# A change to a kernel

A Trainium2 kernel in raw Bass for eight cores. Each change is traced through the code before it is run; then its result is given, and at the end why.

## The inputs

From the reference program:

~~~python
kernel_name = 'mk_hybrid_d1_jaxref_r8_ac3e63'
~~~

The reference program's inputs, by name, type and shape, before any split over the cores:

~~~text
L0_attn_a_x: float32 [16, 512, 128]
L0_attn_a_qkv_w: float32 [128, 384]
L0_attn_a_qkv_b: float32 [384]
L0_attn_a_out_w: float32 [128, 128]
L0_attn_a_out_b: float32 [128]
L0_attn_b_qkv_w: float32 [128, 384]
L0_attn_b_qkv_b: float32 [384]
L0_attn_b_out_w: float32 [128, 128]
L0_attn_b_out_b: float32 [128]
L0_ffn_ln_gamma: float32 [128]
L0_ffn_ln_beta: float32 [128]
L0_ffn_fc1_q: int32 [128, 512]
L0_ffn_fc1_scales: float32 [1, 512]
L0_ffn_fc1_bias: float32 [512]
L0_ffn_fc2_q: int32 [512, 128]
L0_ffn_fc2_scales: float32 [4, 128]
L0_ffn_fc2_bias: float32 [128]
~~~

## The kernel

This version passes the check below. Parts that the changes do not touch are left out, as marked.

~~~python
from contextlib import ExitStack
import concourse.bass as bass
from concourse import mybir
from concourse.alu_op_type import AluOpType as ALU
F32 = mybir.dt.float32
BF16 = mybir.dt.bfloat16
I32 = mybir.dt.int32
ACT = mybir.ActivationFunctionType
AX_X = mybir.AxisListType.X
P = 128
CORES = 8
BATCH, TOK, D = 16, 512, 128
SEQS = BATCH // CORES
HEADS, HD = 16, 8
ROT = HD // 2
FF = 512
LAYERS = 2
ITEMS = LAYERS * SEQS
HALVES = 2 * ITEMS
R = TOK // P
HR = R // 2
HT = TOK // 2
FC = FF // P
GROUPS = 4 * HALVES
STEPS = 4 * GROUPS
TERMS = 8
MAX_TERM = TERMS - 1
MAX_PARTS = 4
MAX_ROWS = 4 * MAX_PARTS
VCOLS = 32
SCALE = HD ** -0.5
EPS = 1e-5
PAIRS_SWAPPED = [p ^ ROT for p in range(32)]
VEC_RING, ACT_RING, PBUF = 3, 4, 4
ROPE_ON_VECTOR = (0,)
SUM_ON_VECTOR = (0, 1)
SPLIT_ON_VECTOR = (0, 1)
LOADS = ((0, 2), (2, 4), (4, 8))
PICKED = (0,)
PICKS = LOADS[0][1]
WARM_UP = (11, 29)
PART_DMAS = 5
LAG, GAP = 10, 10
MAX_T, O_T = 4.6, 2.85
PV_T = 1.75
V_FIRST = 3.2
BEFORE = {"ln_stat": -1, "ln_in": 1, "x_t": 1.5, "qk": 3.5, "swap": 5.5, "rope": 5.5, "rope_sum": 6.55,
          "split_hi": 9.5, "split_rest": 9.6, "first_parts": 7.7, "split_mid": 10.5, "split_lo": 12.1,
          "other_parts": 12, "stack": 13, "v": 4.5}
BY_ITEM = ("first_parts", "other_parts", "stack")
SECOND_SEQUENCE = (4, 14)
BEHIND = {"x_biased": -6, "attn_t": 2.5, "out": 4, "ln_post": 5.5, "h_t": 8.5, "fc1": 10.5, "fc1_b": 11.5,
          "silu": 11.5, "silu_b": 12.6, "x2_base": 13.5, "fc2": 13.5, "next": 17.5}
SOON = (1, 3)
BEHIND_SOON = {"x_biased": -6, "attn_t": 2, "out": 3, "ln_post": 4, "h_t": 6.5, "fc1": 7.5, "fc1_b": 8.7, "silu": 9.5,
               "silu_b": 10.5, "x2_base": 7, "fc2": 11.5, "next": 12.5}
BEFORE_SOON = {"ln_stat": -0.9, "ln_in": 0.9, "x_t": 3, "qk": 4.2, "swap": 5, "rope": 6.2, "rope_sum": 6.25,
               "split_hi": 9, "split_rest": 9.6, "first_parts": 7.5, "split_mid": 10.6, "split_lo": 11.1,
               "other_parts": 11.5, "stack": 12.5, "v": 10}
def max_step(m):
    return m + (GAP if m >= STEPS // 2 else 0)
def exp_step(e):
    return max_step(e) + LAG
def schedule():
    jobs = []
    def at(time, kind, *index):
        jobs.append((time, len(jobs), (kind,) + index))
    def before(time, kind, u):
        if kind not in BY_ITEM:
            at(time, kind, u)
        elif u % 2:
            at(time, kind, u // 2)
    def gather(time, item):
        for pair in range(PICKS if item in PICKED else 0):
            for side in (1, 0):
                at(time + pair, "pick", item, pair, side)
    at(-50, "warm_up", 0)
    for n, kind in enumerate(BEFORE):
        for u in range(2):
            before(n - 40 if kind != "v" else V_FIRST + u, kind, u)
        if kind == "x_t":
            at(n - 40, "pick_tables")
        if kind == "qk":
            at(n - 40, "warm_up", 1)
    at(-2, "prepare")
    gather(-0.1, 0)
    for m in range(STEPS):
        at(max_step(m) + 0.3, "max", m)
        at(exp_step(m), "exp", m)
        at(exp_step(m) + PV_T, "pv", m)
    for n in range(GROUPS):
        last = 4 * n + 3
        at(max_step(last) + 0.35, "split_max", n)
        at(max_step(last) + MAX_T, "max_t", n)
        at(exp_step(last) + PV_T + 0.05, "o_copy", n)
        at(exp_step(last) + O_T, "o_t", n)
    starts = {2 + n: SECOND_SEQUENCE[n] for n in range(2)}
    for u in range(HALVES):
        t = exp_step(16 * u + 15) + O_T
        behind = BEHIND_SOON if u in SOON else BEHIND
        for kind, dt in behind.items():
            if kind in ("fc1", "silu"):
                at(t + dt + 0.1, kind, u, 0)
            elif kind in ("fc1_b", "silu_b"):
                at(t + dt + 0.1, kind[:-2], u, 1)
            elif kind == "fc2" and u == HALVES - 2:
                at(exp_step(STEPS - 1) + O_T + BEHIND["out"] + 0.2, kind, u)
            elif kind != "next":
                at(t + dt + 0.1, kind, u)
        if u + 4 < HALVES:
            starts[u + 4] = t + behind["next"]
        else:
            at(t + BEHIND["next"] + 10, "store", u)
    for u, t in starts.items():
        for kind, dt in (BEFORE_SOON if u - 4 in SOON else BEFORE).items():
            before(t + dt + 0.1, kind, u)
            if kind == "other_parts" and u % 2:
                gather(t + dt + 0.2, u // 2)
    return [job for _, _, job in sorted(jobs)]
JOBS = schedule()
def places(uses):
    return {use: n for n, use in enumerate(use for job in JOBS for use in uses(job))}
VEC = places(lambda job: [job + (0,), job + (1,)] if job[0] == "max" else
             [job] if job[0] in ("v", "o_t", "out", "fc2") or job[0] == "pick" and job[3] == 0 else [])
ACTQ = places(lambda job: [job + (0,), job + (1,)] if job[0] == "exp" else
              [job] if job[0] in ("x_t", "qk", "max_t", "attn_t", "h_t", "fc1") or job[0] == "pick" and job[3] == 1 else [])
def term_slots(side, n):
    return slice(n, MAX_TERM, 3) if side else slice(3 * n, min(3 * n + 3, MAX_TERM))
def half_of(u):
    item, h = divmod(u, 2)
    return item, item % SEQS, item // SEQS, h
def spread(ap, n):
    return ap.unsqueeze(1).broadcast_to([ap.shape[0], n, ap.shape[1]])
def hybrid_layers(nc, x, w_attn, b_qk, b_v, b_out, gamma, beta, fc1_q, fc1_s, fc1_b, fc2_q, fc2_s, fc2_b,
                  cos_t, sin_t, ident_t, max_row_t, out):
    with ExitStack() as ctx:
        def sb(name, shape, dt=F32):
            return ctx.enter_context(nc.sbuf_tensor(name, shape, dt))
        def ps(name, shape, dt=F32):
            return ctx.enter_context(nc.psum_tensor(name, shape, dt))
        def sem(name):
            return ctx.enter_context(nc.semaphore(name))
        qk_dram = nc.dram_tensor("qk_dram", (2, P, TERMS, TOK), BF16, kind="Internal").ap()
# ... lines 144 to 154 left out
        beta_sb = sb("beta_sb", [P, 1])
        q1_int = sb("q1_int", [P, FF], I32)
        q2_int = sb("q2_int", [P, FC, D], I32)
        s1 = sb("s1", [P, FF])
        s2 = sb("s2", [P, FC, D])
        w1 = sb("w1", [P, FF])
        w2 = sb("w2", [P, FC, D])
        fc1_bias = sb("fc1_bias", [P, FC])
        fc2_bias = sb("fc2_bias", [P, D])
        fc2_bias_half = sb("fc2_bias_half", [P, D])
        neg_half = sb("neg_half", [P, HR])
        fill = sb("fill", [P, 2, HT], BF16)
# ... lines 167 to 181 left out
        q_stack, k_stack = [[stack[:, side] for stack in qk_stack] for side in range(2)]
        v_sb = [sb(f"v_sb{i}", [P, R, HEADS, VCOLS]) for i in range(2)]
        neg_max = sb("neg_max", [P, 2, HR, 2, 2])
        max_parts = sb("max_parts", [P, 2, HR, 2, MAX_PARTS, 2], BF16)
# ... lines 186 to 215 left out
        picker_ready = sem("picker_ready")
        v_cleared = sem("v_cleared")
        pool_setup = sem("pool_setup")
        fill_ready = sem("fill_ready")
        fill_written = sem("fill_written")
        ident_bf_ready = sem("ident_bf_ready")
        ffn_weights = sem("ffn_weights")
        vec_filled = sem("vec_filled")
        vec_read = sem("vec_read")
# ... lines 225 to 251 left out
        N_CONST, N_TABLES = 10, 3
        def x_half(seq, h):
            return x_all[:, seq, HR * h:HR * h + HR, :]
        def flat(ap):
            return ap.rearrange("p r d -> p (r d)")
        def x_ready(eng, u):
            _, seq, layer, _ = half_of(u)
            if layer == 0:
                eng.wait_ge(x_loaded[seq], 16)
            else:
                eng.wait_ge(vec_read, VEC["fc2", u - 4] + 1)
        def loads(i, item):
            gathered = i < len(LOADS) and LOADS[i][0] < PICKS
            return sum(not (gathered and n in PICKED) for n in range(item + 1))
        def stack_free(eng, item):
            if item >= 2:
                eng.wait_ge(act_filled, ACTQ["exp", 32 * (item - 1) - 1, 1] + 1)
        def part(u, n):
            return parts[:, :, n, HT * (u % 2):HT * (u % 2) + HT]
        def rope(eng, u):
            h = u % 2
            cols = slice(HT * h, HT * h + HT)
            if u == 0:
                eng.wait_ge(tables_loaded, 16 * N_TABLES)
            eng.wait_ge(act_read, ACTQ["qk", u] + 1)
            if u >= 2:
                eng.wait_ge(rope_sum[h], u // 2)
            eng.tensor_tensor(rope_a[:, h], lin[:, h], spread(cos_sb[:, cols], 2), ALU.mult).then_inc(rope_products[h], 1)
            eng.wait_ge(swapped_ready, u + 1)
            eng.tensor_tensor(rope_b[:, h], swapped[:, h], spread(sin_sb[:, cols], 2), ALU.mult)\
                .then_inc(rope_products[h], 1)
        def rope_add(eng, u):
            h = u % 2
            eng.wait_ge(rope_products[h], 2 * (u // 2) + 2)
            if u >= 2:
                eng.wait_ge(qk_split[h], 3 * (u // 2))
            eng.tensor_tensor(rotated[:, h], rope_a[:, h], rope_b[:, h], ALU.add).then_inc(rope_sum[h], 1)
        def split_rest(eng, u):
            h = u % 2
            eng.wait_ge(qk_hi[h], u // 2 + 1)
            eng.tensor_tensor(rest[:, h], rotated[:, h], part(u, 0), ALU.subtract).then_inc(qk_split[h], 1)
        def split_lo(eng, u):
            h = u % 2
            eng.wait_ge(qk_split[h], 3 * (u // 2) + 2)
            eng.tensor_tensor(part(u, 2), rest[:, h], part(u, 1), ALU.subtract).then_inc(qk_split[h], 1)
        @block.sync
        def _(sp):
            def query_part_out(n, t, m):
                sp.dma_start(qk_dram[0, :, t:t + m, :], parts[:, 0, n:n + 1].to_broadcast([P, m, TOK]))\
                    .then_inc(parts_written, 16)
            def first_parts_out(item):
                if item:
                    for i, loaded in enumerate(k_loaded):
                        sp.wait_ge(loaded, 16 * loads(i, item - 1))
                    for i, loaded in enumerate(q_loaded):
                        sp.wait_ge(loaded, 16 * loads(i, item - 1))
                for hi in qk_hi:
                    sp.wait_ge(hi, item + 1)
                query_part_out(0, 0, 3)
                sp.dma_start(qk_dram[1, :, 6, :], parts[:, 1, 0]).then_inc(parts_written, 16)
            def other_parts_out(item):
                for split in qk_split:
                    sp.wait_ge(split, 3 * item + 2)
                query_part_out(1, 3, 3)
                for split in qk_split:
                    sp.wait_ge(split, 3 * item + 3)
                sp.dma_start(qk_dram[1, :, 0:6, :].rearrange("p (o n) t -> p o (n t)", o=2),
                             parts[:, 1].rearrange("p n t -> p (n t)").unsqueeze(1).broadcast_to([P, 2, 3 * TOK]))\
                    .then_inc(parts_written, 16)
                query_part_out(2, 6, 1)
            def stack_in(item):
# ... lines 323 to 325 left out
                sp.wait_ge(parts_written, 16 * PART_DMAS * (item + 1))
                src = qk_dram.rearrange("w (p s d) t n -> (s d t) w p n", s=2, d=HD)
                stack = qk_stack[item % 2]
                low, high = slice(0, HT), slice(HT, TOK)
                picked = PICKS if item in PICKED else 0
                for i, (first, end) in enumerate(LOADS):
                    if first < picked:
# ... lines 333 to 353 left out
            for dst, src in (
                (out_bias[:, :, :].rearrange("p l n -> p (l n)"), b_out.to_broadcast([P, LAYERS * D])),
                (q1_int[:, :], fc1_q), (s1[:, :], fc1_s.to_broadcast([P, FF])),
                (q2_int[:, :, :], fc2_q.rearrange("(c p) n -> p c n", p=P)),
                (s2[:, :, :].rearrange("p c n -> p (c n)"), fc2_s.to_broadcast([P, FF])),
                (fc1_bias[:, :], fc1_b), (fc2_bias[:, :], fc2_b.to_broadcast([P, D])),
                (gamma_sb[:, :], gamma), (beta_sb[:, :], beta),
            ):
                sp.dma_start(dst, src).then_inc(const_loaded, 16)
            for job in JOBS:
                kind, u = job[0], job[1] if len(job) > 1 else None
                if kind == "first_parts":
                    first_parts_out(u)
# ... lines 367 to 376 left out
        def _(pe):
            def vec_slot(job):
                n = VEC[job]
                if n >= VEC_RING:
                    pe.wait_ge(vec_read, n + 1 - VEC_RING)
                return vec_bank[n % VEC_RING]
            def act_slot(use):
                n = ACTQ[use]
                if n >= ACT_RING:
                    pe.wait_ge(act_read, n + 1 - ACT_RING)
                return act_bank[n % ACT_RING]
            def transpose_half(dst, src):
                for r in range(HR):
                    mm = nc.tensor.transpose(dst[:, r * P:(r + 1) * P], src[:, r, :], ident[:, :])
                return mm
            def score_max(m):
                item, qt, a, g = m // 32, 2 * (m // 16 % 2) + m // 2 % 2, m % 2, m // 4 % 4
                for i, (first, _) in enumerate(LOADS):
                    if m % 32 == 2 * first and not (item in PICKED and first < PICKS):
                        pe.wait_ge(k_loaded[i], 16 * loads(i, item))
                        pe.wait_ge(q_loaded[i], 16 * loads(i, item))
                if m % 32 == 16:
                    pe.wait_ge(q_loaded[len(LOADS)], 16 * (item + 1))
                if item in PICKED and m % 32 < PICKS:
                    pe.wait_ge(act_read, ACTQ["pick", item, m % 32, 1] + 1)
                    pe.wait_ge(vec_read, VEC["pick", item, m % 32, 0] + 1)
                for s in range(2):
                    rows = slice(64 * s, 64 * s + 64)
                    nc.tensor.matmul(vec_slot(("max", m, s))[:, :], q_stack[item % 2][rows, 2 * g + a, qt * P:(qt + 1) * P],
                                     k_stack[item % 2][rows, 2 * g + a, :], start=True, stop=True).then_inc(vec_filled, 1)
            def score_exp(e):
                item, h, g, kc, n = e // 32, e // 16 % 2, e // 4 % 4, e % 4, e // 4
                if kc == 0:
                    pe.wait_ge(rows_loaded[n % 2], 16 * (n // 2 + 1))
                banks = [act_slot(("exp", e, s)) for s in range(2)]
                for a in range(2):
                    for s in range(2):
                        rows = slice(64 * s, 64 * s + 64)
                        mm = nc.tensor.matmul(banks[s][:, a * HT:(a + 1) * HT],
                                              k_stack[item % 2][rows, 2 * g + a, kc * P:(kc + 1) * P],
                                              q_stack[item % 2][rows, 2 * g + a, h * HT:(h + 1) * HT],
                                              start=True, stop=True)
                        if a == 1:
                            mm.then_inc(act_filled, 1)
            def weighted_sum(e):
                item, g, kc, n = e // 32, e // 4 % 4, e % 4, e // 4
                if e % 32 == 0:
                    pe.wait_ge(vec_read, VEC["v", 2 * item + 1] + 1)
                if kc == 0 and n:
                    pe.wait_ge(o_copied, n)
                pe.wait_ge(act_read, ACTQ["exp", e, 1] + 1)
                for a in range(2):
                    for s in range(2):
                        j = 2 * a + s
                        mm = nc.tensor.matmul(o_bank[32 * j:32 * j + 32, 0:HT], v_sb[item % 2][:, kc, 4 * g + j, :],
                                              probs[:, e % PBUF, s, a, :], start=kc == 0, stop=kc == R - 1)
                mm.then_inc(pv_done, 1)
            for job in JOBS:
                kind, u = job[0], job[1] if len(job) > 1 else None
                if kind == "warm_up":
                    pe.wait_ge(fill_ready, 2)
                    if u:
                        pe.wait_ge(act_read, ACTQ["qk", 1] + 1)
                    for _ in range(WARM_UP[u]):
                        nc.tensor.matmul(o_bank[:, :], fill[:, 0, 0:P], fill[:, :, :].rearrange("p s n -> p (s n)"),
                                         start=True, stop=True)
                elif kind == "pick":
                    _, item, pair, side = job
                    if job == ("pick", PICKED[0], 0, 1):
                        pe.wait_ge(picker_ready, 6)
                    for split in qk_split:
                        pe.wait_ge(split, 3 * (item + 1))
                    bank = act_slot(job) if side else vec_slot(job)
                    for n in range(3):
                        mm = nc.tensor.matmul(bank[:, :], picker[:, side, n, pair].rearrange("p a t -> p (a t)"),
                                              parts[:, side, n, :], start=n == 0, stop=n == 2)
                    mm.then_inc(act_filled if side else vec_filled, 1)
                elif kind == "max":
                    score_max(u)
                elif kind == "exp":
                    score_exp(u)
                elif kind == "pv":
                    weighted_sum(u)
                elif kind == "max_t":
                    if u == 0:
                        pe.wait_ge(ident_bf_ready, 1)
                    pe.wait_ge(max_split, 4 * (u + 1))
                    bank = act_slot(job)[:, 0:HT // 2].bitcast(BF16)
                    for r in range(HR):
# ... lines 466 to 468 left out
                elif kind == "o_t":
                    pe.wait_ge(o_copied, u + 1)
                    bank = vec_slot(job)
                    for r in range(HR):
# ... lines 473 to 475 left out
                elif kind == "x_t":
                    if u == 0:
                        pe.wait_ge(ident_loaded, 16)
                    pe.wait_ge(xn_ready, u + 1)
                    transpose_half(act_slot(job), xn[:, u % 2]).then_inc(act_filled, 1)
                elif kind == "qk":
                    item, _, layer, h = half_of(u)
                    if item == 0:
                        pe.wait_ge(w_loaded, 48)
                    elif item == SEQS:
                        pe.wait_ge(const_loaded, 16 * N_CONST)
                    pe.wait_ge(act_read, ACTQ["x_t", u] + 1)
                    bank = act_slot(job)
                    for i in range(2):
# ... lines 490 to 500 left out
                elif kind == "attn_t":
                    pe.wait_ge(vec_read, VEC["o_t", 4 * u + 3] + 1)
                    transpose_half(act_slot(job), attn[:, u % 2]).then_inc(act_filled, 1)
                elif kind == "out":
                    _, _, layer, _ = half_of(u)
                    pe.wait_ge(act_read, ACTQ["attn_t", u] + 1)
                    bank = vec_slot(job)
                    for r in range(HR):
# ... lines 509 to 511 left out
                elif kind == "h_t":
                    pe.wait_ge(hn_ready, u + 1)
                    transpose_half(act_slot(job), hn[:, u % 2]).then_inc(act_filled, 1)
                elif kind == "fc1":
                    if u == 0:
                        pe.wait_ge(ffn_weights, 4)
                    pe.wait_ge(act_read, ACTQ["h_t", u] + 1)
                    bank = act_slot(job)
                    for i in range(2):
                        c = 2 * job[2] + i
                        mm = nc.tensor.matmul(bank[:, i * HT:(i + 1) * HT], w1[:, c * P:(c + 1) * P], hT[:, u % 2, :],
                                              start=True, stop=True)
                    mm.then_inc(act_filled, 1)
                elif kind == "fc2":
                    pe.wait_ge(silu_done, 2 * (u + 1))
                    bank = vec_slot(job)
                    for r in range(HR):
                        for c in range(FC):
                            mm = nc.tensor.matmul(bank[:, r * P:(r + 1) * P], act_sb[:, u % 2, c, r * P:(r + 1) * P],
                                                  w2[:, c, :], start=c == 0, stop=c == FC - 1)
                    mm.then_inc(vec_filled, 1)
        @block.scalar
        def _(act):
            for job in JOBS:
                kind, u = job[0], job[1] if len(job) > 1 else None
                if job in ACTQ:
                    act.wait_ge(act_filled, ACTQ[job] + 1)
# ... lines 539 to 583 left out
                    nc.scalar.activation(k_stack[item % 2][:, pair, :], act_bank[ACTQ[job] % ACT_RING][:, :], ACT.Identity,
                                         bias=max_row[:, 0:1]).then_inc(act_read, 1)
                elif kind == "split_hi":
                    if u >= 2 and u // 2 - 1 in PICKED:
                        act.wait_ge(act_filled, ACTQ["pick", u // 2 - 1, PICKS - 1, 1] + 1)
                        act.wait_ge(vec_filled, VEC["pick", u // 2 - 1, PICKS - 1, 0] + 1)
                    if u >= 2:
                        act.wait_ge(parts_written, 16 * PART_DMAS * (u // 2))
                    act.wait_ge(rope_sum[u % 2], u // 2 + 1)
                    nc.scalar.copy(part(u, 0), rotated[:, u % 2]).then_inc(qk_hi[u % 2], 1)
                elif kind == "attn_t":
                    if u >= 2:
                        act.wait_ge(vec_filled, VEC["out", u - 2] + 1)
                    nc.scalar.copy(attnT[:, u % 2, :], act_bank[ACTQ[job] % ACT_RING][:, 0:HT]).then_inc(act_read, 1)
                elif kind == "h_t":
                    if u == 0:
                        act.wait_ge(const_loaded, 16 * N_CONST)
                    if u >= 2:
                        act.wait_ge(act_filled, ACTQ["fc1", u - 2, 1] + 1)
                    nc.scalar.activation(hT[:, u % 2, :], act_bank[ACTQ[job] % ACT_RING][:, 0:HT], ACT.Identity,
                                         bias=beta_sb[:, 0:1], scale=gamma_sb[:, 0:1]).then_inc(act_read, 1)
                elif kind == "fc1":
                    pair = slice(2 * job[2], 2 * job[2] + 2)
                    if u:
                        act.wait_ge(silu_done, 2 * (u - 1) + job[2] + 1)
                    bank = act_bank[ACTQ[job] % ACT_RING]
                    for i in range(2):
                        c = 2 * job[2] + i
                        ev = nc.scalar.activation(fc1_y[:, c, :], bank[:, i * HT:(i + 1) * HT], ACT.Identity,
                                                  bias=fc1_bias[:, c:c + 1])
                    ev.then_inc(act_read, 1)
                    act.wait_ge(act_read, ACTQ[job] + 1)
                    nc.scalar.activation(fc1_t[:, pair, :], fc1_y[:, pair, :], ACT.Tanh, scale=0.5).then_inc(tanh_done, 1)
        @block.vector
        def _(dve):
            nc.vector.memset(fill[:, 0, :], 0.0).then_inc(fill_ready, 1)
            nc.vector.memset(fill[:, 1, :], 1.0).then_inc(fill_ready, 1)
            def ln_stats(stats, mean_var, src, u, stat):
                for r in range(HR):
                    st = nc.vector.bn_stats(stats[:, u % 2, r, :], src[:, r, :])
                st.then_inc(stat, 1)
                dve.wait_ge(stat, 2 * u + 1)
                for r in range(HR):
                    ag = nc.vector.bn_aggr(mean_var[:, u % 2, r, :], stats[:, u % 2, r, :])
                ag.then_inc(stat, 1)
            for job in JOBS:
                kind, u = job[0], job[1] if len(job) > 1 else None
                bank = None
                if job in VEC:
                    dve.wait_ge(vec_filled, VEC[job] + 1)
                    bank = vec_bank[VEC[job] % VEC_RING]
                if kind == "max":
                    n, qt, a = u // 4, u // 2 % 2, u % 2
                    if u % 4 == 0 and n >= 2:
                        dve.wait_ge(max_split, 4 * (n - 1))
                    for s in range(2):
                        place = VEC["max", u, s]
                        dve.wait_ge(vec_filled, place + 1)
                        nc.vector.tensor_reduce(neg_max[:, n % 2, qt, s:s + 1, a], vec_bank[place % VEC_RING][:, :], AX_X,
                                                ALU.max, negate=True).then_inc(vec_read, 1)
                elif kind == "pick" and job[3] == 0:
                    _, item, pair, _ = job
                    stack_free(dve, item)
                    nc.vector.tensor_copy(q_stack[item % 2][:, pair, :], bank[:, :]).then_inc(vec_read, 1)
                elif kind == "pick_tables":
                    dve.wait_ge(ident_loaded, 16)
                    dve.wait_ge(picker_cleared, 1)
                    for side in range(2):
                        for n in range(3):
                            dst = picker[:, side, n, :, :, term_slots(side, n)]
                            nc.vector.tensor_copy(dst, ident[:, 0:PICKS * P // TERMS].rearrange("p (a w) -> p a w", a=PICKS)
                                                  .unsqueeze(3).broadcast_to(list(dst.shape))).then_inc(picker_ready, 1)
                elif kind == "v":
                    item, _, layer, h = half_of(u)
                    if u == 0:
                        dve.wait_ge(v_cleared, 4)
                        dve.wait_ge(w_loaded, 48)
                    if item >= 2:
                        dve.wait_ge(pv_done, 32 * (item - 1))
                    for r in range(HR):
                        ev = nc.vector.tensor_tensor(
                            v_sb[item % 2][:, HR * h + r, :, 0:HD],
                            bank[:, r * P:(r + 1) * P].rearrange("p (m d) -> p m d", d=HD),
                            v_bias[:, layer, :].rearrange("p (m d) -> p m d", d=HD), ALU.add)
                    ev.then_inc(vec_read, 1)
                elif kind == "o_t":
                    half, g = divmod(u, 4)
                    rows = bank[:, 0:HT].rearrange("p (r j c) -> p r j c", r=HR, c=VCOLS)
                    if g == 0 and half >= 2:
                        dve.wait_ge(act_filled, ACTQ["attn_t", half - 2] + 1)
                    nc.vector.reciprocal(l_inv[:, u % 2], rows[:, :, :, HD]).then_inc(l_inverted, 1)
                    dve.wait_ge(l_inverted, u + 1)
                    nc.vector.tensor_tensor(
                        attn[:, half % 2, :, 32 * g:32 * g + 32].rearrange("p r (j d) -> p r j d", d=HD),
                        rows[:, :, :, 0:HD], l_inv[:, u % 2].unsqueeze(3).broadcast_to([P, HR, 4, HD]), ALU.mult)\
                        .then_inc(vec_read, 1)
                elif kind == "out":
                    dve.wait_ge(x_biased_done, u + 1)
                    if u >= 2:
                        dve.wait_ge(x2_base_done, 3 * (u - 1))
                    nc.vector.tensor_tensor(flat(x1[:, u % 2]), bank[:, 0:HT], flat(x_biased[:, u % 2]), ALU.add)\
                        .then_inc(vec_read, 1)
                    dve.wait_ge(vec_read, VEC[job] + 1)
                    ln_stats(stats_post, mv_post, x1[:, u % 2], u, ln_post_stat)
                elif kind == "ln_post":
                    dve.wait_ge(ln_post_rstd, 4 * u + 2)
                    if u >= 2:
                        dve.wait_ge(act_filled, ACTQ["h_t", u - 2] + 1)
                    for r in range(HR):
                        nm = nc.vector.tensor_scalar(hn[:, u % 2, r, :], x1[:, u % 2, r, :], mv_post[:, u % 2, r, 0:1],
                                                     rstd_post[:, u % 2, 1, r:r + 1], ALU.subtract, ALU.mult)
                    nm.then_inc(hn_ready, 1)
                elif kind == "silu":
                    i = job[2]
                    pair = slice(2 * i, 2 * i + 2)
                    dve.wait_ge(tanh_done, 2 * u + i + 1)
                    if i == 0 and u >= 2:
                        dve.wait_ge(vec_filled, VEC["fc2", u - 2] + 1)
                    nc.vector.scalar_tensor_tensor(
                        out=act_sb[:, u % 2, pair, :].rearrange("p c n -> p (c n)"),
                        in0=fc1_t[:, pair, :].rearrange("p c n -> p (c n)"), scalar=1.0,
                        in1=fc1_y[:, pair, :].rearrange("p c n -> p (c n)"),
                        op0=ALU.add, op1=ALU.mult).then_inc(silu_done, 1)
                elif kind == "fc2":
                    _, seq, _, h = half_of(u)
                    dve.wait_ge(x2_base_done, 3 * (u + 1))
                    nc.vector.tensor_tensor(flat(x_half(seq, h)), bank[:, 0:HT], flat(x2_base[:, u % 2]), ALU.add)\
                        .then_inc(vec_read, 1)
                elif kind == "ln_stat":
                    _, seq, _, h = half_of(u)
                    x_ready(dve, u)
                    if u >= 2:
                        dve.wait_ge(xn_ready, u - 1)
                    ln_stats(stats_in, mv_in, x_half(seq, h), u, ln_in_stat)
                elif kind == "ln_in":
                    _, seq, _, h = half_of(u)
                    dve.wait_ge(ln_in_rstd, 2 * (u + 1))
                    if u >= 2:
                        dve.wait_ge(act_filled, ACTQ["x_t", u - 2] + 1)
                    for r in range(HR):
                        nm = nc.vector.tensor_scalar(xn[:, u % 2, r, :], x_all[:, seq, HR * h + r, :],
                                                     mv_in[:, u % 2, r, 0:1], rstd_in[:, u % 2, r:r + 1],
                                                     ALU.subtract, ALU.mult)
                    nm.then_inc(xn_ready, 1)
                elif kind == "swap":
                    h = u % 2
                    dve.wait_ge(act_read, ACTQ["qk", u] + 1)
                    if u >= 2:
                        dve.wait_ge(rope_products[h], 2 * (u // 2))
                    nc.vector.stream_shuffle(swapped[:, h].rearrange("p w t -> p (w t)"),
                                             lin[:, h].rearrange("p w t -> p (w t)"), PAIRS_SWAPPED)\
                        .then_inc(swapped_ready, 1)
                elif kind == "split_mid":
                    h = u % 2
                    dve.wait_ge(qk_split[h], 3 * (u // 2) + 1)
                    nc.vector.tensor_copy(part(u, 1), rest[:, h]).then_inc(qk_split[h], 1)
                elif kind == "rope" and u in ROPE_ON_VECTOR:
                    rope(nc.vector, u)
                elif kind == "rope_sum" and u in SUM_ON_VECTOR:
                    rope_add(nc.vector, u)
                elif kind == "split_rest" and u in SPLIT_ON_VECTOR:
                    split_rest(nc.vector, u)
                elif kind == "split_lo" and u in SPLIT_ON_VECTOR:
                    split_lo(nc.vector, u)
                elif kind == "prepare":
                    dve.wait_ge(ident_loaded, 16)
                    nc.vector.tensor_copy(ident_bf[:, :], ident[:, :]).then_inc(ident_bf_ready, 1)
        @block.gpsimd
        def _(pool):
            nc.gpsimd.memset(neg_half[:, :], -0.5).then_inc(pool_setup, 1)
            nc.gpsimd.memset(picker[:, :, :, :, :, :], 0.0).then_inc(picker_cleared, 1)
            for i in range(2):
                nc.gpsimd.memset(max_parts[:, i, :, :, MAX_PARTS - 1, :], 0.0).then_inc(pool_setup, 1)
            pool.wait_ge(pool_setup, 3)
            def clear_v():
                for i in range(2):
                    nc.gpsimd.memset(v_sb[i][:, :, :, :], 0.0).then_inc(v_cleared, 1)
                pool.wait_ge(v_cleared, 2)
                for i in range(2):
                    nc.gpsimd.memset(v_sb[i][:, :, :, HD:HD + 1], 1.0).then_inc(v_cleared, 1)
            for job in JOBS:
                kind, u = job[0], job[1] if len(job) > 1 else None
                if kind == "ln_stat":
                    pool.wait_ge(ln_in_stat, 2 * (u + 1))
                    if u >= 2:
                        pool.wait_ge(xn_ready, u - 1)
                    nc.gpsimd.tensor_scalar(var_in[:, u % 2], mv_in[:, u % 2, :, 1], EPS, None, ALU.add)\
                        .then_inc(ln_in_rstd, 1)
                    pool.wait_ge(ln_in_rstd, 2 * u + 1)
                    nc.gpsimd.tensor_tensor(rstd_in[:, u % 2], var_in[:, u % 2], neg_half[:, :], ALU.pow)\
                        .then_inc(ln_in_rstd, 1)
                    if u == 1:
                        clear_v()
                elif kind == "rope" and u not in ROPE_ON_VECTOR:
                    rope(nc.gpsimd, u)
                elif kind == "rope_sum" and u not in SUM_ON_VECTOR:
                    rope_add(nc.gpsimd, u)
                elif kind == "split_rest" and u not in SPLIT_ON_VECTOR:
                    split_rest(nc.gpsimd, u)
                elif kind == "split_lo" and u not in SPLIT_ON_VECTOR:
                    split_lo(nc.gpsimd, u)
                elif kind == "prepare":
                    pool.wait_ge(const_loaded, 16 * N_CONST)
                    nc.gpsimd.tensor_scalar(w1[:, :], q1_int[:, :], -128.0, None, ALU.add).then_inc(ffn_weights, 1)
                    nc.gpsimd.tensor_scalar(w2[:, :, :], q2_int[:, :, :], -128.0, 0.25, ALU.add, ALU.mult)\
                        .then_inc(ffn_weights, 1)
                    nc.gpsimd.tensor_scalar(fc2_bias_half[:, :], fc2_bias[:, :], 0.5, None, ALU.mult)
                    pool.wait_ge(ffn_weights, 2)
                    nc.gpsimd.tensor_tensor(w1[:, :], w1[:, :], s1[:, :], ALU.mult).then_inc(ffn_weights, 1)
                    nc.gpsimd.tensor_tensor(w2[:, :, :], w2[:, :, :], s2[:, :, :], ALU.mult).then_inc(ffn_weights, 1)
                elif kind == "split_max":
                    n = 4 * u
                    part, whole = max_parts[:, u % 2], neg_max[:, u % 2]
                    pool.wait_ge(vec_read, VEC["max", n + 3, 1] + 1)
                    if u >= 2:
                        pool.wait_ge(act_filled, ACTQ["max_t", u - 2] + 1)
                    nc.gpsimd.tensor_copy(part[:, :, :, 0, :], whole).then_inc(max_split, 1)
                    pool.wait_ge(max_split, n + 1)
                    nc.gpsimd.tensor_tensor(max_rest[:, :, :, :], whole, part[:, :, :, 0, :], ALU.subtract)\
                        .then_inc(max_split, 1)
                    pool.wait_ge(max_split, n + 2)
                    nc.gpsimd.tensor_copy(part[:, :, :, 1, :], max_rest[:, :, :, :]).then_inc(max_split, 1)
                    pool.wait_ge(max_split, n + 3)
                    nc.gpsimd.tensor_tensor(part[:, :, :, 2, :], max_rest[:, :, :, :], part[:, :, :, 1, :],
                                            ALU.subtract).then_inc(max_split, 1)
                elif kind == "x_biased":
                    _, seq, layer, h = half_of(u)
                    if u == 0:
                        pool.wait_ge(const_loaded, 16 * N_CONST)
                    x_ready(pool, u)
                    if u >= 2:
                        pool.wait_ge(vec_read, VEC["out", u - 2] + 1)
                    nc.gpsimd.tensor_tensor(x_biased[:, u % 2], x_half(seq, h), spread(out_bias[:, layer, :], HR), ALU.add)\
                        .then_inc(x_biased_done, 1)
                elif kind == "ln_post":
                    var, terms = mv_post[:, u % 2, :, 1], var_post[:, u % 2]
                    pool.wait_ge(ln_post_stat, 2 * (u + 1))
                    nc.gpsimd.tensor_scalar(terms[:, 1], var, 1.0 + EPS, EPS * EPS, ALU.mult, ALU.add)\
                        .then_inc(ln_post_rstd, 1)
                    pool.wait_ge(ln_post_rstd, 4 * u + 1)
                    nc.gpsimd.tensor_tensor(rstd_post[:, u % 2, 1], terms[:, 1], neg_half[:, :], ALU.pow)\
                        .then_inc(ln_post_rstd, 1)
                    nc.gpsimd.tensor_scalar(terms[:, 0], var, EPS, None, ALU.add).then_inc(ln_post_rstd, 1)
                    pool.wait_ge(ln_post_rstd, 4 * u + 3)
                    nc.gpsimd.tensor_tensor(rstd_post[:, u % 2, 0], terms[:, 0], neg_half[:, :], ALU.pow)\
                        .then_inc(ln_post_rstd, 1)
                elif kind == "x2_base":
                    if u == 0:
                        pool.wait_ge(ffn_weights, 4)
                    pool.wait_ge(ln_post_rstd, 4 * (u + 1))
                    for r in range(HR):
                        nm = nc.gpsimd.tensor_scalar(h0[:, r, :], x1[:, u % 2, r, :], mv_post[:, u % 2, r, 0:1],
                                                     rstd_post[:, u % 2, 0, r:r + 1], ALU.subtract, ALU.mult)
                    nm.then_inc(x2_base_done, 1)
                    pool.wait_ge(x2_base_done, 3 * u + 1)
                    nc.gpsimd.tensor_tensor(x1_h0[:, :, :], x1[:, u % 2], h0[:, :, :], ALU.add).then_inc(x2_base_done, 1)
                    pool.wait_ge(x2_base_done, 3 * u + 2)
                    if u >= 2:
                        pool.wait_ge(vec_read, VEC["fc2", u - 2] + 1)
                    nc.gpsimd.tensor_tensor(x2_base[:, u % 2], x1_h0[:, :, :], spread(fc2_bias_half[:, :], HR), ALU.add)\
                        .then_inc(x2_base_done, 1)
def kernel(**inputs):
# ... lines 846 to 848 left out
    a = {n: np.asarray(v) for n, v in inputs.items()}
    cols = (np.arange(HEADS)[:, None] * HD + np.concatenate([np.arange(i, HD, 2) for i in range(2)])[None]).ravel()
    w_attn, b_qk, b_v, b_out = [], [], [], []
    for n in ("L0_attn_a", "L0_attn_b"):
# ... lines 853 to 857 left out
        b_out.append(a[f"{n}_out_b"])
    freqs = (np.float32(10000.0) ** (np.arange(0, HD, 2.0, dtype=np.float32) / HD)).astype(np.float32)
    angles = np.arange(TOK, dtype=np.float32)[:, None] * freqs[None, :]
    order = (np.arange(P)[None, :] * R + np.arange(R)[:, None]).ravel()
    cos, sin = np.cos(angles)[order].T, np.sin(angles)[order].T
    cos_t = np.tile(np.concatenate([cos, cos]), (HEADS, 1)).astype(np.float32)
    sin_t = np.tile(np.concatenate([-sin, sin]), (HEADS, 1)).astype(np.float32)
    x = a["L0_attn_a_x"].reshape(CORES, SEQS, P, R * D)
    shared = {
        "w_attn": np.stack(w_attn), "b_qk": np.stack(b_qk), "b_v": np.concatenate(b_v)[None], "b_out": np.concatenate(b_out)[None],
        "gamma": a["L0_ffn_ln_gamma"].reshape(D, 1), "beta": a["L0_ffn_ln_beta"].reshape(D, 1),
        "fc1_q": a["L0_ffn_fc1_q"], "fc1_s": a["L0_ffn_fc1_scales"].reshape(1, FF),
# ... lines 870 to 872 left out
        "cos_t": cos_t, "sin_t": sin_t, "ident_t": np.eye(P, dtype=np.float32),
        "max_row_t": (np.arange(P) % TERMS == MAX_TERM).astype(np.float32)[:, None],
    }
    shared = {f"in_{n}": np.ascontiguousarray(v) for n, v in shared.items()}
    maps = [{"in_x": np.ascontiguousarray(x[core]), **shared} for core in range(CORES)]
    nc = bacc.Bacc("TRN2", target_bir_lowering=False, num_devices=1)
    args = [nc.dram_tensor(n, v.shape, mybir.dt.from_np(v.dtype), kind="ExternalInput").ap() for n, v in maps[0].items()]
    args.append(nc.dram_tensor("out_0", (SEQS, P, R * D), F32, kind="ExternalOutput").ap())
# ... lines 881 to 885 left out
~~~

## The check

Each version is built for the chip and then run in the instruction-level simulator with its race detector on. The run must end, and the outputs must be finite and agree with the reference within bounds. A version can fail by a data race, a semaphore race, a deadlock, NaN or inf, wrong values, a read of memory that it has not written, or a refusal by the build. The simulator fills memory that was never written with NaN and refuses most reads of bytes that still belong to an earlier tile. The race detector takes semaphore waits and drains, with what follows from them, as order. Queue order serves between TensorE's matmuls and transposes, except in the row-tile case below; on another engine it does not order a compute instruction's write after an earlier compute instruction's read, whatever the distance. It also counts as data races, when nothing orders them, two engines on one PSUM bank and 32-partition quadrant, reads included; two matmuls from different row tiles of one tiling mode into one bank and quadrant; and two Pool instructions in which different Q7 cores both read or both write the same 16 partitions, the cores being counted from each operand's start partition. A wait on an engine's compute instruction covers its earlier compute instructions. Most reads of SBUF or PSUM bytes last written under another tensor's name are refused, padding included.

## Change 1, to the kernel above

~~~diff
--- before.py
+++ after.py
@@ -32,7 +32,7 @@
 EPS = 1e-5
 PAIRS_SWAPPED = [p ^ ROT for p in range(32)]
 VEC_RING, ACT_RING, PBUF = 3, 4, 4
-ROPE_ON_VECTOR = (0,)
+ROPE_ON_VECTOR = (0, 1)
 SUM_ON_VECTOR = (0, 1)
 SPLIT_ON_VECTOR = (0, 1)
 LOADS = ((0, 2), (2, 4), (4, 8))
@@ -83,6 +83,10 @@
         if kind == "qk":
             at(n - 40, "warm_up", 1)
     at(-2, "prepare")
+    at(4.6, "ones", 0)
+    at(17.5, "ones", 1)
+    for n in range(4):
+        at(18.7 + 1.6 * n, "weights", n)
     gather(-0.1, 0)
     for m in range(STEPS):
         at(max_step(m) + 0.3, "max", m)
@@ -422,6 +426,8 @@
                 item, g, kc, n = e // 32, e // 4 % 4, e % 4, e // 4
                 if e % 32 == 0:
                     pe.wait_ge(vec_read, VEC["v", 2 * item + 1] + 1)
+                    if item < 2:
+                        pe.wait_ge(v_cleared, 2 * item + 2)
                 if kc == 0 and n:
                     pe.wait_ge(o_copied, n)
                 pe.wait_ge(act_read, ACTQ["exp", e, 1] + 1)
@@ -618,6 +624,7 @@
         def _(dve):
             nc.vector.memset(fill[:, 0, :], 0.0).then_inc(fill_ready, 1)
             nc.vector.memset(fill[:, 1, :], 1.0).then_inc(fill_ready, 1)
+            nc.vector.memset(v_sb[0][:, :, :, :], 0.0).then_inc(v_cleared, 1)
             def ln_stats(stats, mean_var, src, u, stat):
                 for r in range(HR):
                     st = nc.vector.bn_stats(stats[:, u % 2, r, :], src[:, r, :])
@@ -655,8 +662,9 @@
                                                   .unsqueeze(3).broadcast_to(list(dst.shape))).then_inc(picker_ready, 1)
                 elif kind == "v":
                     item, _, layer, h = half_of(u)
+                    if item < 2:
+                        dve.wait_ge(v_cleared, 2 * item + 2 if item else 1)
                     if u == 0:
-                        dve.wait_ge(v_cleared, 4)
                         dve.wait_ge(w_loaded, 48)
                     if item >= 2:
                         dve.wait_ge(pv_done, 32 * (item - 1))
@@ -755,12 +763,6 @@
             for i in range(2):
                 nc.gpsimd.memset(max_parts[:, i, :, :, MAX_PARTS - 1, :], 0.0).then_inc(pool_setup, 1)
             pool.wait_ge(pool_setup, 3)
-            def clear_v():
-                for i in range(2):
-                    nc.gpsimd.memset(v_sb[i][:, :, :, :], 0.0).then_inc(v_cleared, 1)
-                pool.wait_ge(v_cleared, 2)
-                for i in range(2):
-                    nc.gpsimd.memset(v_sb[i][:, :, :, HD:HD + 1], 1.0).then_inc(v_cleared, 1)
             for job in JOBS:
                 kind, u = job[0], job[1] if len(job) > 1 else None
                 if kind == "ln_stat":
@@ -772,8 +774,6 @@
                     pool.wait_ge(ln_in_rstd, 2 * u + 1)
                     nc.gpsimd.tensor_tensor(rstd_in[:, u % 2], var_in[:, u % 2], neg_half[:, :], ALU.pow)\
                         .then_inc(ln_in_rstd, 1)
-                    if u == 1:
-                        clear_v()
                 elif kind == "rope" and u not in ROPE_ON_VECTOR:
                     rope(nc.gpsimd, u)
                 elif kind == "rope_sum" and u not in SUM_ON_VECTOR:
@@ -782,15 +782,25 @@
                     split_rest(nc.gpsimd, u)
                 elif kind == "split_lo" and u not in SPLIT_ON_VECTOR:
                     split_lo(nc.gpsimd, u)
-                elif kind == "prepare":
+                elif kind == "ones":
+                    if u == 1:
+                        nc.gpsimd.memset(v_sb[1][:, :, :, :], 0.0).then_inc(v_cleared, 1)
+                    pool.wait_ge(v_cleared, 2 * u + 1)
+                    nc.gpsimd.memset(v_sb[u][:, :, :, HD:HD + 1], 1.0).then_inc(v_cleared, 1)
+                elif kind == "weights":
                     pool.wait_ge(const_loaded, 16 * N_CONST)
-                    nc.gpsimd.tensor_scalar(w1[:, :], q1_int[:, :], -128.0, None, ALU.add).then_inc(ffn_weights, 1)
-                    nc.gpsimd.tensor_scalar(w2[:, :, :], q2_int[:, :, :], -128.0, 0.25, ALU.add, ALU.mult)\
-                        .then_inc(ffn_weights, 1)
-                    nc.gpsimd.tensor_scalar(fc2_bias_half[:, :], fc2_bias[:, :], 0.5, None, ALU.mult)
-                    pool.wait_ge(ffn_weights, 2)
-                    nc.gpsimd.tensor_tensor(w1[:, :], w1[:, :], s1[:, :], ALU.mult).then_inc(ffn_weights, 1)
-                    nc.gpsimd.tensor_tensor(w2[:, :, :], w2[:, :, :], s2[:, :, :], ALU.mult).then_inc(ffn_weights, 1)
+                    if u == 0:
+                        nc.gpsimd.tensor_scalar(w1[:, :], q1_int[:, :], -128.0, None, ALU.add).then_inc(ffn_weights, 1)
+                    elif u == 1:
+                        nc.gpsimd.tensor_scalar(w2[:, :, :], q2_int[:, :, :], -128.0, 0.25, ALU.add, ALU.mult)\
+                            .then_inc(ffn_weights, 1)
+                        nc.gpsimd.tensor_scalar(fc2_bias_half[:, :], fc2_bias[:, :], 0.5, None, ALU.mult)
+                    elif u == 2:
+                        pool.wait_ge(ffn_weights, 1)
+                        nc.gpsimd.tensor_tensor(w1[:, :], w1[:, :], s1[:, :], ALU.mult).then_inc(ffn_weights, 1)
+                    else:
+                        pool.wait_ge(ffn_weights, 2)
+                        nc.gpsimd.tensor_tensor(w2[:, :, :], w2[:, :, :], s2[:, :, :], ALU.mult).then_inc(ffn_weights, 1)
                 elif kind == "split_max":
                     n = 4 * u
                     part, whole = max_parts[:, u % 2], neg_max[:, u % 2]
~~~

### Trace

1. The hunks in order.
 - `ROPE_ON_VECTOR = (0, 1)`: rope of u=1 moves from Pool to Vector (`rope_a[:,1]`, `rope_b[:,1]`, `rope_products[1]`).
 - `schedule()`: new jobs `ones` 0 at 4.6, `ones` 1 at 17.5, and `weights` 0 to 3 at 18.7, 20.3, 21.9 and 23.5.
 - `weighted_sum`: at e=0 and e=32 TensorE also waits on `v_cleared` >= 2 and 4.
 - Vector prologue: a memset of `v_sb[0]`, `v_cleared` +1.
 - Vector `v`: the wait on `v_cleared` becomes 1 for item 0 and 4 for item 1.
 - Pool: `clear_v` and its call are gone.
 - Pool: `prepare` gives way to `ones` (clear of `v_sb[1]`, ones columns, `v_cleared`) and `weights` (`w1`, `w2`, `fc2_bias_half`, `ffn_weights`).

2. Rope of u=1 on Vector. Is every input still covered? `rope` waits `act_read` for ("qk", 1) before it reads `lin[:,1]`, and `swapped_ready` >= 2 before it reads `swapped[:,1]`. The `tables_loaded` wait is taken only at u=0, which also runs on Vector and earlier in its queue, so that wait now stands ahead of u=1 too. In the prologue both `swap` jobs precede both `rope` jobs in the `BEFORE` order, so the shuffles are issued first. `rope_add` of u=1 waits `rope_products[1]` >= 2. Pool's u=3 waits `rope_sum[1]` >= 1 before it overwrites `rope_a[:,1]`. Vector's `swap` of u=3 waits `rope_products[1]` >= 2. The increments of `rope_products[1]` are separated by those waits. This move holds.

3. The `weights` chain. `weights` 0 takes `ffn_weights` to 1 and `weights` 1 takes it to 2. `weights` 2 waits 1 before it rereads `w1`, and `weights` 3 waits 2 before it rereads `w2`. The last value is 4, which TensorE's `fc1` at u=0 and Pool's `x2_base` at u=0 wait for. `fc2_bias_half` is written in `weights` 1 without an increment, ahead of the third and fourth increments on the same engine, and a wait on an engine's compute instruction covers its earlier compute instructions. The operands are SBUF only, as the Trainium skill's GPSIMD page requires. `x_biased` and `h_t` at u=0 carry their own `const_loaded` waits, so neither loses one with `prepare`.

4. The values of `v_cleared`. Vector's memset gives 1. `ones` 0 waits 1, writes column 8 of `v_sb[0]`, and gives 2. `ones` 1 clears `v_sb[1]` for 3, waits 3, writes column 8 and gives 4. Vector's `v` at u=0 and u=1 waits 1, its own clear, and writes columns 0 to 7, disjoint from Pool's column 8. TensorE waits 2 before e=0, so it sees the ones of item 0. At e=32 it waits 4. The bytes are all written under their own name before use, and the total of 4 agrees with the waits.

5. When does each wait stand in its queue? HALVES is 8, GROUPS 32, STEPS 128, and `max_step(m)` is m below 64. `starts` begins as {2: 4, 3: 14}. For u=2, u-4 is -2, and for u=3 it is -1; neither is in `SOON = (1, 3)`, so both use `BEFORE`, where `"v": 4.5`. The `v` jobs therefore come at 4 + 4.5 + 0.1 = 8.6 for u=2 and 18.6 for u=3. The starts for u=4 to 7 are added later and leave these alone.
 `half_of(2)` gives item 1. The expression `2 * item + 2 if item else 1` groups as (2·1 + 2) if item, so Vector waits for 4 at time 8.6 in its job order. The third and fourth increments come only from `ones` 1, at 17.5 in Pool's job order.

6. Can Pool reach `ones` 1 while Vector stands at `v` 2? The times only sort the lists; each engine then takes its list in order and stops at an unmet wait. Pool's jobs between 8.6 and 17.5 have to be checked for a dependence on later Vector jobs.
 - `split_max` 0 is at 3.35, after max 3 at 3.3: Vector has done it.
 - `split_max` 1 is at 7.35, after max 7 at 7.3: also done.
 - `split_max` 2 is at 11 + 0.35 = 11.35. It runs `pool.wait_ge(vec_read, VEC["max", n + 3, 1] + 1)` with n=8, so it needs the reduce of max 11.
 Vector's max 8 is at 8.3, before `v` 2; max 9, 10 and 11 are at 9.3, 10.3 and 11.3, behind it. `VEC` numbers follow the same job order, so `vec_read` cannot reach the place of ("max", 11, 1) until `v` 2 has itself incremented `vec_read`.

7. Does anything else let either side through? All printed increments of `v_cleared` are the four in step 4. At the block it is at most 2: Vector's prologue and `ones` 0, which is at 4.6 and ahead of `split_max` 2. Vector sits in `dve.wait_ge(v_cleared, 4)`; Pool sits in the wait for `vec_read`. All printed increments of `vec_read` are in the Vector block. TensorE cannot supply either count: it fills banks and increments `vec_filled`, and it too stops once the `VEC_RING` of 3 is not drained. The left-out lines named in the code belong to TensorE, Scalar, `kernel`, `stack_in` and declarations; nothing printed has them raise these two counts.
 A second Pool job confirms it: `ln_stat` of u=3 is at 14 - 1 + 0.1 = 13.1 and waits `ln_in_stat` >= 8, raised only by Vector's own `ln_stat` of u=3, also behind `v` 2 and ahead of `ones` 1.

8. Was the wait harmless in the former code? There the clear ran on Pool inside `ln_stat` u=1, at a negative time, and `v` 0 waited for all 4, so Vector never depended on a Pool job later than its own place. Moving the second clear to 17.5 while `v` 2 stays at 8.6 creates the cycle. The `v_cleared` wait added for TensorE at e=32 is late enough by itself: pv 32 is at 32 + 10 + 1.75 = 43.75. The Vector wait is the one that cannot be met.

9. Could something fail ahead of the stop? Steps 2 to 4 found no unordered access or ambiguous count in the new lines, and the operands look legal. The cycle is Vector `v` 2 → `v_cleared` 4 → Pool `ones` 1 → Pool `split_max` 2 → Vector max 11 → Vector `v` 2. It follows from program order and so holds on every schedule, early in the run. The forecast is a hang.

Verdict before the run: it deadlocks (chance of passing: 3 in 100).

### Result

The version deadlocked.

~~~text
DeadlockException: Deadlock detected!
simulate(): machine quiescent with 17 timeline(s) still parked — deadlock:
  Core 0: DVE waits for PL, PL waits for DVE.
  Core 0: DVE is stuck at I-4092 (TensorTensor, kernel.py:672): v_cleared (Sem108) is 2 an
~~~

## Trying a fix

Steps 5 to 7 found it: DVE is held in `v` 2 with `v_cleared` (Sem108) at 2, needing 4, while PL waits for DVE. The message is cut there. `ones` 1 must precede `split_max` 2 on Pool; 7.5 does so and keeps Vector's wait.

~~~diff
--- before.py
+++ after.py
@@ -85,5 +85,5 @@
     at(-2, "prepare")
     at(4.6, "ones", 0)
-    at(17.5, "ones", 1)
+    at(7.5, "ones", 1)
     for n in range(4):
         at(18.7 + 1.6 * n, "weights", n)
~~~

At 7.5, `ones` 1 follows `split_max` 1 (7.35), whose reduce of max 7 stands ahead of `v` 2 on Vector. Pool then raises `v_cleared` to 3 and 4 without needing anything behind `v` 2. The third and fourth increments stay behind Vector's first and Pool's second, so the waits for 1 and 2 remain unambiguous. No space or total changes. The remaining risk is a fault in the rope or weights moves that the early stop hid. Chance of passing: 91 in 100.

The patched version passed the check.

The run confirms that nothing else in change 1, as patched, fails the check; the patched version was not run on a chip. The patch cures the fault with no wait added or loosened, and gives up only the late place of the clear of `v_sb[1]`. "`ones` 1 must precede `split_max` 2" is too weak a bound: it has to stand ahead of Pool's `rope` of u=2 at 9.6, and 7.5 does.

## Why change 1 failed

The rule comes from the code: each engine takes `JOBS` in order, so a wait must not need a job that is itself, or stands behind, one that needs a job behind that wait on the waiter's own queue. A job that needs only what the waiter has already passed, as `split_max` 1 does, is harmless. In the first passing kernel `clear_v` ran in the prologue, which protected `v`.

A chip would hang as well (not run): the waits are in the program, and the Trainium skill's page on debugging hangs lists unsatisfiable semaphore waits as a cause.

The trace in hindsight. The forecast of a hang was right. Steps 5 and 6 decided it: the wait for 4 at 8.6 against increments at 17.5, with Pool in need of Vector in between.

Step 7 is false in "Pool sits in the wait for `vec_read`": `rope` of u=2 comes on Pool at 4 + 5.5 + 0.1 = 9.6, before `split_max` 2 at 11.35, and waits for `swapped_ready` >= 3 from Vector's `swap` of u=2, also at 9.6 and behind `v` 2. Step 6 leaves that `rope` out of the Pool jobs that it checks between 8.6 and 17.5. The cycle in step 9 through `split_max` 2 is a true one, since that job too is ahead of `ones` 1 and needs max 11; it is only not the block that Pool meets first.

The value of at most 2 in step 7 is confirmed by the message. The pass settles that the rope move and the `weights` split, unchanged in the patched version, meet the check. Step 7 also lists the left-out lines wrongly: some are in the sync queue's own code, for example the rest of its job loop. It takes it that no left-out line raises the two counts; for `v_cleared` the message bears this out.

To carry over. When a clear moves to a later job on another engine's in-order queue, list every wait for its count, and check that neither the clear nor any job ahead of it on that queue needs, directly or through another engine, a job behind such a wait. To name the block that is met first, take the earliest such job.
